# A change to a kernel

A Trainium2 kernel in raw Bass. Each change is traced through the code before it is run; then its result is given, and at the end why.

## The inputs

From the reference program:

~~~python
kernel_name = 'mk_xattn_ffn_d1_seqx_r8_e41e6f'
_drawn_inputs = setup_inputs
def setup_inputs(seed: int=0):
    np.random.seed(seed)
    _w = jnp.asarray
    def _rec_inputs():
        import jax
        import jax.numpy as jnp
        _rk = jax.random.key(seed)
        x = 7.22e-05 + 1 * jax.random.normal(jax.random.fold_in(_rk, 1), (32, 64, 256), jnp.float32)
        _lenS = 64 - jax.random.randint(jax.random.fold_in(_rk, 7), (32,), 0, max(1, 64 // 4) + 1, jnp.int32)
        _lenS2 = 64 - jax.random.randint(jax.random.fold_in(_rk, 8), (32,), 0, max(1, 64 // 4) + 1, jnp.int32)
        _ctx_2048P = jax.random.normal(jax.random.fold_in(_rk, 11), (32, 16, 256), jnp.float32)
        _ctx_2048c = jax.random.dirichlet(jax.random.fold_in(_rk, 511), 0.3 * jnp.ones((16,), jnp.float32), (32, 64))
        _ctx_2048t = jnp.einsum('bsk,bkd->bsd', _ctx_2048c, _ctx_2048P)
        _ctx_2048t = _ctx_2048t * jax.lax.rsqrt(jnp.mean(jnp.square(_ctx_2048t)) + 1e-12) * 0.953939
        ctx_2048 = 4.13588e-05 + 0.999923 * (_ctx_2048t + 0.3 * jax.random.normal(jax.random.fold_in(_rk, 611), (32, 64, 256), jnp.float32))
        return (x, ctx_2048)
    x, ctx_2048 = _rec_inputs()
    def _L0_xattn_setup():
        import jax, jax.numpy as jnp
        import numpy as np
        N_HEAD = 8
        key = jax.random.key(seed)
        k1, k2, k3 = jax.random.split(key, 3)
        b, d, m = (4, 128, 256)
        c, n = (128, 256)
        q = jax.random.normal(k1, (b, d, m), dtype=jnp.float32)
        k = jax.random.normal(k2, (d // d * b, d, n), dtype=jnp.float32).reshape(b, d, n)
        v = jax.random.normal(k3, (b, c, n), dtype=jnp.float32)
        return {'q': q, 'k': k, 'v': v}
    _L0_xattn_all = _L0_xattn_setup()
    _L0_xattn_in = {k: v for k, v in _L0_xattn_all.items() if k in ()}
    del _L0_xattn_all
    def _L0_ffn_setup():
        import jax, jax.numpy as jnp
        import numpy as np
        NUM_EXPERTS = 8
        TOP_K = 2
        EMB = 256
        MLP = 512
        B, S = (4, 128)
        key = jax.random.key(seed)
        ks = jax.random.split(key, 5)
        scale_x = 1.0
        return {'x': jax.random.normal(ks[0], (B, S, EMB), dtype=jnp.float32), 'gate_kernel': jax.random.normal(ks[1], (EMB, NUM_EXPERTS), dtype=jnp.float32) / np.sqrt(EMB), 'w0_kernel': jax.random.normal(ks[2], (NUM_EXPERTS, EMB, MLP), dtype=jnp.float32) / np.sqrt(EMB), 'w1_kernel': jax.random.normal(ks[3], (NUM_EXPERTS, EMB, MLP), dtype=jnp.float32) / np.sqrt(EMB), 'wo_kernel': jax.random.normal(ks[4], (NUM_EXPERTS, MLP, EMB), dtype=jnp.float32) / np.sqrt(MLP)}
    _L0_ffn_all = _L0_ffn_setup()
    _L0_ffn_in = {k: v for k, v in _L0_ffn_all.items() if k in ('gate_kernel', 'w0_kernel', 'w1_kernel', 'wo_kernel')}
    del _L0_ffn_all
    return {'x': x, 'ctx_2048': ctx_2048, 'L0_ffn_gate_kernel': _L0_ffn_in['gate_kernel'], 'L0_ffn_w0_kernel': _L0_ffn_in['w0_kernel'], 'L0_ffn_w1_kernel': _L0_ffn_in['w1_kernel'], 'L0_ffn_wo_kernel': _L0_ffn_in['wo_kernel']}
def setup_inputs(seed=0):
    import zlib
    import numpy as np
    out = dict(_drawn_inputs(seed))
    spreads = {}
    factors = {}
    for name, (base, spread) in spreads.items():
        noise = np.random.default_rng([zlib.crc32(name.encode()), seed]).standard_normal(out[name].shape)
        drawn = base * np.exp(spread * noise) if base else spread * noise
        out[name] = jnp.asarray(drawn.astype(out[name].dtype))
    for name, factor in factors.items():
        out[name] = (out[name] * factor).astype(out[name].dtype)
    return out
~~~

## The kernel

This version passes the check below. Parts that the changes do not touch are left out, as marked.

~~~python
import concourse.bass as bass
from concourse import mybir
from contextlib import ExitStack
def xattn_ffn_kernel(nc, x, ctx_in, gate_w, w0, w1, wo, out):
    f32 = mybir.dt.float32
    f16 = mybir.dt.float16
    bf16 = mybir.dt.bfloat16
    i32 = mybir.dt.int32
    u32 = mybir.dt.uint32
    ALU = mybir.AluOpType
    ACT = mybir.ActivationFunctionType
    AX = mybir.AxisListType
    P = 128
    B, S, M = x.shape
    HD = 8
    T = B * S // P
    ST = T // 2
    G = P // HD
    PAIRS = G // 2
    EPS = 1e-5
    SCALE = float(HD) ** -0.5
    QPARTS, KPARTS = 2, 3
    HR = QPARTS * KPARTS * HD
    MXP = 2
    ROWS = HR + MXP
    IMG = 64 + HR
# ... lines 27 to 29 left out
    STEPS = T * PAIRS
    PTN = 8
    EXPS = 3
    BW = 64
    SLOT_OF_Q = (1, 3, 2, 0)
    WINDOW = ((9, 36), (45, 63), (18, 45), (0, 9))
    E, _, F = w0.shape
# ... lines 37 to 55 stand in the diff
    for p in range(PAIRS):
        slots["k", p] = len(slots)
        slots["q", p] = len(slots)
    for i in range(-LEAD, STEPS):
        t, p = i // PAIRS, i % PAIRS
        if i >= 0:
            slots["exp", i, 0] = len(slots)
            slots["exp", i, 1] = len(slots)
        if p == TURN and 0 <= t + 1 < T:
            slots["max", t + 1] = len(slots)
        if (t, p) in v_at:
            slots["v", v_at[t, p]] = len(slots)
        if (t, p) in rows_at:
# ... lines 69 to 77 stand in the diff
        def sb(name, shape, dt=f32):
            return ctx.enter_context(nc.sbuf_tensor(name, shape, dt))
        def sem(name):
            return ctx.enter_context(nc.semaphore(name))
        def tile_of(a, t):
            rows = a.rearrange("b r m -> (b r) m")[P * t:P * t + P]
            return rows.rearrange("(p hd) m -> hd p m", p=PAIRS)
        x_rows = x.rearrange("(s u c) r m -> s (c r) u m", u=2, c=2)
        q_img = nc.dram_tensor("q_img", [3, IMG, PAIRS * 2 * M], f16).ap()
# ... lines 87 to 103 left out
        ident = sb("ident", [P, P])
        identh = sb("identh", [P, P], f16)
# ... lines 106 to 117 left out
        K = [sb(f"K{i}", [P, PAIRS, 2, M], bf16) for i in range(3)]
# ... lines 119 to 123 left out
        pvs = sb("pvs", [P, 2, 2, M])
# ... lines 125 to 127 left out
        num = sb("num", [P, 2, M])
        xn = sb("xn", [P, 2, M])
        zero = sb("zero", [1, M])
        mone = sb("mone", [P, T])
        tri = sb("tri", [P, P], f16)
        ones = sb("ones", [P, P], f16)
        iota_e = sb("iota_e", [P, E])
        iota_s = sb("iota_s", [P, P], f16)
        iota_t = sb("iota_t", [P, NT], f16)
        token1 = sb("token1", [P, T], f16)
        spare = sb("spare", [P, T, E], f16)
        spare_own = sb("spare_own", [P, E], f16)
        spare_any = sb("spare_any", [E, 1], f16)
        spare_diag = sb("spare_diag", [E, E], f16)
        spare_of = sb("spare_of", [P, E])
        expert_c = sb("expert_c", [P, NT])
        pad_of = sb("pad_of", [P, NT])
# ... lines 145 to 147 left out
        top = K[2][:, 0, 0].bitcast(f32).rearrange("p (t e) -> p t e", e=E)
        first = pt.rearrange("p s u m -> p (s u m)").bitcast(f16)
# ... lines 150 to 156 left out
        topi = K[2][:, 1, 0].bitcast(u32).rearrange("p (t e) -> p t e", e=E)
        chosen = sb("chosen", [P, TOPK, T])
        gap = sb("gap", [P, T])
        e2 = sb("e2", [P, T])
        norm = sb("norm", [P, T])
# ... lines 162 to 168 stand in the diff
        unperm = sb("unperm", [P, 2, P])
        stats3 = sb("stats3", [P, 4, 6])
# ... lines 171 to 180 stand in the diff
        past_end = num.rearrange("p u m -> p (u m)")[:, 0:NT * E].rearrange("p (i e) -> p i e", e=E)
        expert_f = sb("expert_f", [P, NT])
        expert_of = sb("expert_of", [P, NT], i32)
        tok = sb("tok", [P, NT])
# ... lines 185 to 190 stand in the diff
        onehot_s = K[0].rearrange("p j u m -> p (j u m)").bitcast(f16).rearrange("p (k t s) -> p k t s", k=TOPK, t=T)
        rest = q_sb.rearrange("p t m -> p (t m)").bitcast(f16)
        n_oh = TOPK * T * NT
        onehot_t = rest[:, 0:n_oh].rearrange("p (k t i) -> p k t i", k=TOPK, t=T)
        told = rest[:, n_oh:(1 + PAY) * n_oh].rearrange("p (c k t i) -> p c k t i", c=PAY, k=TOPK, t=T)
# ... lines 196 to 201 left out
        max_ps = [ctx.enter_context(nc.psum_tensor(f"max_ps{i}", [P, 2, 2, M], f32)) for i in range(2)]
        ring_ps = [ctx.enter_context(nc.psum_tensor(f"ring_ps{i}", [P, 2, M], f32)) for i in range(EXPS)]
        pv_ps = ctx.enter_context(nc.psum_tensor("pv_ps", [P, 2, M], f32))
        y_ps = [pv_ps, ring_ps[2]]
# ... lines 206 to 231 left out
        max_read = sem("max_read")
# ... lines 233 to 250 left out
        x2l_done = sem("x2l_done")
# ... lines 252 to 257 left out
        weights_done = sem("weights_done")
# ... lines 259 to 270 left out
        top_done = sem("top_done")
        gap_done = sem("gap_done")
        tables = sem("tables")
        norm_in = sem("norm_in")
        norm_done = sem("norm_done")
# ... lines 276 to 285 stand in the diff
        x_turned = sem("x_turned")
        xT_done = sem("xT_done")
        h0_full = sem("h0_full")
        h1_full = sem("h1_full")
# ... lines 290 to 296 left out
        spare_done = sem("spare_done")
        spare_turned = sem("spare_turned")
        diag_done = sem("diag_done")
        block = ctx.enter_context(nc.Block())
        def bank(key):
            return ring_ps[slots[key] % EXPS]
# ... lines 303 to 307 left out
        def flat(a):
            return a.rearrange("p u m -> p (u m)")
        class Slots:
# ... lines 311 to 314 left out
            def at(self, d):
# ... lines 316 to 329 left out
        def _(sp):
# ... lines 331 to 345 left out
            def load_qk(g):
                if g >= 3:
                    sp.wait_ge(ring_full, slots["exp", PAIRS * (2 * (g - 3) + 2) - 1, 1] + 1)
# ... lines 349 to 356 left out
            def load_max(t):
                sp.wait_ge(ring_read, slots["max", t] + 1)
# ... lines 359 to 365 left out
            def store_last_rows(n):
                i = n - (ST - 2)
                sp.wait_ge(ln3_done, i + 1)
                if i == 0:
                    sp.dma_start(xrow_rows[ST - 2], last[0][:, 2]).then_inc(rowl_out, 16)
                    sp.dma_start(xacc_rows[ST - 2], last[0][:, 0]).then_inc(x2l_out, 16)
                else:
                    u = i - 1
                    sp.dma_start(xrow_rows[ST - 1][:, u, :], normed_last[2 + u]).then_inc(rowl_out, 16)
                    sp.dma_start(xacc_rows[ST - 1][:, u, :], x2_last[2 + u]).then_inc(x2l_out, 16)
            def store_acc(s):
                sp.wait_ge(pv_read, 2 * s + 2)
                sp.dma_start(acc[s].rearrange("r f n -> r (f n)"),
                             pvs.rearrange("p f u m -> p (f u m)")).then_inc(acc_out, 16)
# ... lines 380 to 387 left out
            def load_num(s):
# ... lines 389 to 395 left out
                sp.dma_start(xn[:, :, :], x_rows[s]).then_inc(num_in, 16)
# ... lines 397 to 399 left out
            def load_rb(s):
# ... lines 401 to 403 left out
                sp.dma_start(rb.rearrange("p u m -> p (u m)"),
                             rden[s][:, None, :].broadcast_to([G, HD, 2 * M])).then_inc(num_in, 16)
# ... lines 406 to 455 left out
        def _(g):
# ... lines 457 to 562 left out
            for q in range(4):
                o = (HD + 1) * (q % 3)
                to = slice(32 * q, 32 * q + 32)
# ... lines 566 to 596 left out
            g.wait_ge(norm_in, 1)
            g.tensor_tensor(norm[:, :], norm[:, :], mone[:, :], ALU.pow).then_inc(norm_done, 1)
# ... lines 599 to 605 left out
            def scatter(sl):
# ... lines 607 to 609 left out
                g.indirect_dma_start(xacc, bass.IndirectOffsetOnAxis(ap=sidx[sl.par][:, 0:1], axis=0), y_sb[sl.par],
                                     None, compute_op=ALU.add).then_inc(y_out, 16)
# ... lines 612 to 625 left out
        def _(a):
            def evac_v(g):
                ps = flat(bank(("v", g))).rearrange("p (b x) -> p b x", x=32)
# ... lines 629 to 631 left out
                a.wait_ge(ring_full, slots["v", g] + 1)
# ... lines 633 to 635 left out
            def evac_stack(which, p, stack):
                a.wait_ge(ring_full, slots[which, p] + 1)
# ... lines 638 to 646 left out
            def evac_rows(m):
                w = len(unit_tiles[m]) * M
                a.wait_ge(ring_full, slots["rows", m] + 1)
                a.activation(gT.rearrange("p k t -> p (k t)")[:, 0:w], flat(bank(("rows", m)))[:, 0:w],
                             ACT.Copy).then_inc(ring_read, 1)
            def evac_logits(m):
                a0, n = unit_tiles[m][0], len(unit_tiles[m])
                a.wait_ge(ring_full, slots["logits", m] + 1)
                a.activation(lgs[:, a0:a0 + n, :], bank(("logits", m))[:, 0:n, 0:E], ACT.Copy).then_inc(ring_read, 1)
            def exp(i, h):
# ... lines 657 to 659 left out
                a.wait_ge(ring_full, slots[key] + 1)
                a.activation(pt[:, (2 * i + h) % PTN, :, :], bank(key)[:, :, :], ACT.Exp, scale=SCALE).then_inc(ring_read, 1)
            def evac_pv(t):
# ... lines 663 to 667 left out
                a.activation(pvs[:, :, t % 2, :], pv_ps[:, :, :], ACT.Copy).then_inc(pv_read, 1)
# ... lines 669 to 691 left out
            for i in range(STEPS):
# ... lines 693 to 698 left out
                    evac_max(t + 1)
                if (t, p) in v_at:
                    evac_v(v_at[t, p])
                if (t, p) in rows_at:
                    evac_rows(rows_at[t, p])
# ... lines 704 to 714 stand in the diff
                if sl.has(-2):
                    a.wait_ge(h1_full, sl.t - 1)
                a.activation(xT[sl.par], ring_ps[1][:, 0, :], ACT.Copy).then_inc(xT_done, 1)
            def evac_inter(sl):
                a.wait_ge(inter_turned, sl.t + 1)
                if sl.has(-2):
                    a.wait_ge(y_full, sl.t - 1)
                a.activation(interT[sl.par], flat(ring_ps[0]), ACT.Copy).then_inc(interT_done, 1)
            evac_x(Slots(0, 0))
            def experts(sl):
                if sl.has(-1):
                    evac_inter(sl.at(-1))
                if sl.has(0):
# ... lines 728 to 730 left out
                    a.activation(sil[sl.par], flat(max_ps[sl.par][:, 0]), ACT.Silu).then_inc(sil_done, 1)
                if sl.has(1):
                    evac_x(sl.at(1))
            run_slots(a, experts)
        @block.vector
        def _(v):
# ... lines 737 to 743 left out
            def ln1_close(a, b):
# ... lines 745 to 749 left out
                v.tensor_scalar(veps[:, a:b], mv[:, a:b, 1], EPS, None, ALU.add).then_inc(veps_done, 1)
# ... lines 751 to 753 left out
            def ln1_bias(a, b, n):
                v.wait_ge(rstd_done, n)
                v.scalar_tensor_tensor(nbias[:, a:b], mv[:, a:b, 0], -1.0, rstd[:, a:b],
                                       op0=ALU.mult, op1=ALU.mult).then_inc(nbias_done, 1)
# ... lines 758 to 762 left out
            for t in range(2):
                v.tensor_scalar(q_sb[:, t, :], q_sb[:, t, :], mv[:, t, 0:1], rstd[:, t:t + 1],
                                ALU.subtract, ALU.mult).then_inc(qn_done, 1)
# ... lines 766 to 768 left out
            v.tensor_tensor(qpart0[:, 1], q_sb[:, 0:2, :], qpart0[:, 0], ALU.subtract).then_inc(q_split, 1)
# ... lines 770 to 773 left out
            def reduce(n):
                t, p = n // PAIRS, n % PAIRS
                v.wait_ge(max_full, n + 1)
                v.tensor_reduce(mx[:, t % 2, :, :, p].rearrange("q mt h -> q h mt"), max_ps[n % 2][:, :, :, :],
                                axis=AX.X, op=ALU.max).then_inc(max_read, 1)
            def parts(t):
                b = t % 2
                v.wait_ge(max_read, PAIRS * (t + 1))
                if t >= 2:
                    v.wait_ge(ring_full, slots["max", t - 2] + 1)
                v.tensor_scalar(mp[:, b, :, :, 0, :], mx[:, b, :, :, :], -1.0 / MXSCALE, None,
                                ALU.mult).then_inc(mp_chain, 1)
                v.wait_ge(mp_chain, t + 1)
                v.scalar_tensor_tensor(mp[:, b, :, :, 1, :], mx[:, b, :, :, :], -1.0 / MXSCALE, mp[:, b, :, :, 0, :],
                                       op0=ALU.mult, op1=ALU.subtract).then_inc(mp_done, 1)
            def rows_stats(m):
# ... lines 790 to 793 left out
                if m > 0:
                    v.wait_ge(ln2_done, m)
                for u in range(2):
                    v.bn_aggr(mv2[:, u, :], stats2[:, u, :]).then_inc(ln2, 1)
# ... lines 798 to 803 stand in the diff
                for t in tiles:
# ... lines 805 to 816 stand in the diff
                    v.wait_ge(rd_out, s * 16)
                v.reciprocal(rd[:, :], den[:, :]).then_inc(rd_done, 1)
            for i in range(-LEAD, STEPS - LEAD):
                t, p = i // PAIRS, i % PAIRS
# ... lines 821 to 828 left out
                elif n == PAIRS:
                    v.memset(pv_ps[:, :, :], 0.0).then_inc(pv_fill, 1)
# ... lines 831 to 834 left out
                if t >= 4 and t % 2 == 0 and p == 7:
                    rows_stats((t - 4) // 2)
            links = [0]
            def then(op):
# ... lines 839 to 858 stand in the diff
                then(v.tensor_tensor(inv, ps[:, 0, 0, :], inv, ALU.mult))
                if i < 2:
                    v.wait_ge(xg_in, 16)
                else:
                    v.wait_ge(xl_in, 16)
                v.tensor_tensor(x2_i, inv, x2_i, ALU.add).then_inc(x2l_done, 1)
                v.wait_ge(x2l_done, i + 1)
            def stats_last(x, a):
# ... lines 867 to 871 left out
                v.tensor_scalar(veps3[:, a:a + n], mv3[:, a:a + n, 1], EPS, None, ALU.add).then_inc(veps3_done, 1)
            def norm_last(out, x, a, n):
                v.wait_ge(rstd3_done, n)
                for i in range(len(x)):
                    last_op = v.tensor_scalar(out[i], x[i], mv3[:, a + i, 0:1], rstd3[:, a + i:a + i + 1],
                                              ALU.subtract, ALU.mult)
                last_op.then_inc(ln3_done, 1)
# ... lines 879 to 886 stand in the diff
            residual_last(0)
# ... lines 888 to 918 stand in the diff
            shift = 1
            while shift < E:
                then(v.tensor_tensor(ends[1 - end][:, lead_e:], ends[end][:, lead_e:],
# ... lines 922 to 952 stand in the diff
            then(v.tensor_copy(tok[:, :], pv_ps[:, 0, 0:NT]))
# ... lines 954 to 979 stand in the diff
                                 iota_e[:, None, :].broadcast_to([P, NT, E]), ALU.is_equal))
            then(v.tensor_tensor(past_end[:, :, :], past_end[:, :, :],
                                 spare_of[:, None, :].broadcast_to([P, NT, E]), ALU.mult))
            then(v.tensor_reduce(pad_of[:, :], past_end[:, :, :], axis=AX.X, op=ALU.add))
            then(v.tensor_scalar(pad_of[:, :], pad_of[:, :], 1.0, None, ALU.max))
            then(v.scalar_tensor_tensor(empty[:, :], tok[:, :], 0.0, pad_of[:, :], op0=ALU.is_equal, op1=ALU.mult))
            then(v.scalar_tensor_tensor(row_of[:, :], tok[:, :], -1.0, empty[:, :], op0=ALU.add, op1=ALU.add))
            def experts(sl):
                if sl.has(2):
                    next_gather(sl.at(2))
                if sl.has(0):
# ... lines 991 to 994 left out
                    v.tensor_tensor(inter[sl.par], sil[sl.par], flat(max_ps[sl.par][:, 1]), ALU.mult).then_inc(inter_done, 1)
                if sl.peeled and sl.t == 1:
                    v.wait_ge(weights_full, 1)
                    then(v.tensor_copy(wlow[:, :], y_ps[1][:, 1, NT:2 * NT]))
# ... lines 999 to 1005 stand in the diff
                    if sl.has(-3):
                        v.wait_ge(y_out, (done.t - 1) * 16)
                    v.tensor_copy(sidx[done.par][:, :], row_of[:, bass.ds(done.t, 1)])
                    v.tensor_scalar(y_sb[done.par], y_ps[done.par][:, 0, :], wslot[:, bass.ds(done.t, 1)], None,
                                    ALU.mult).then_inc(y_done, 1)
            run_slots(v, experts)
        @block.tensor
        def _(pe):
            def scores_max(n):
                t, p = n // PAIRS, n % PAIRS
                g, u = t // 2, t % 2
                if g == 0 and u == 0:
                    pe.wait_ge(ring_read, slots["q", p] + 1)
                if p == 0 and u == 0 and g > 0:
                    pe.wait_ge(qk_in[g % 3], ((g - 1) // 3 + 1 if g % 3 == 0 else g // 3 + 1) * 64)
                if n >= 2:
                    pe.wait_ge(max_read, n - 1)
                for mt in range(2):
                    for h in range(2):
                        r = 64 * h
                        last = nc.tensor.matmul(max_ps[n % 2][:, h, mt, :],
                                                lhsT=Q[g % 3][r:r + HR, p, u, mt * P:(mt + 1) * P],
                                                rhs=K[g % 3][r:r + HR, p, u, :], start=True, stop=True)
                last.then_inc(max_full, 1)
            def free_ring(key):
                n = slots[key]
                if n >= EXPS:
                    pe.wait_ge(ring_read, n - EXPS + 1)
            def make_v(g):
# ... lines 1035 to 1038 left out
                ps = flat(bank(("v", g)))
                for u in range(2):
                    for nt in range(2):
                        i = 2 * u + nt
                        last = nc.tensor.matmul(ps[:, i * P:(i + 1) * P], lhsT=c_sb[:, 2 * g + u, nt * P:(nt + 1) * P],
                                                rhs=perm[:, :], start=True, stop=True)
                last.then_inc(ring_full, 1)
            def make_stack(p):
                for which, parts, b0, n in (("k", kpart0, 0, KPARTS), ("q", qpart0, KPARTS, QPARTS)):
                    free_ring((which, p))
                    if p == 0:
                        pe.wait_ge(k_split if which == "k" else q_split, 1)
                    for b in range(n):
                        last = nc.tensor.matmul(flat(bank((which, p)))[0:IMG, :], lhsT=pick[:, b0 + b, p, :],
                                                rhs=parts[:, b].rearrange("p u m -> p (u m)"), start=(b == 0), stop=(b == n - 1))
                    last.then_inc(ring_full, 1)
            def turn_max(t):
                free_ring(("max", t))
                pe.wait_ge(mp_done, t + 1)
                for mt in range(2):
                    last = nc.tensor.transpose(bank(("max", t))[0:2 * MXP * PAIRS, 0, 64 * mt:64 * mt + 64].bitcast(f16),
                                               mp[:, t % 2, mt].rearrange("p h r j -> p (h r j)"), identh[:, :])
                last.then_inc(ring_full, 1)
            def turn_rows(m):
                free_ring(("rows", m))
                n = len(unit_tiles[m])
                if m < ST - 2:
                    rows_of = [normed[:, u, :] for u in range(n)]
                    pe.wait_ge(ln2_done, m + 1)
                else:
                    rows_of = [normed_last[t - (T - 4)] for t in unit_tiles[m]]
                    pe.wait_ge(ln3_done, m - (ST - 2) + 1)
                for u in range(n):
                    for k in range(KC):
                        last = nc.tensor.transpose(bank(("rows", m))[:, u, k * P:(k + 1) * P], rows_of[u][:, k * P:(k + 1) * P],
                                                   ident[:, :])
                last.then_inc(ring_full, 1)
            def unpermute(i):
# ... lines 1077 to 1090 stand in the diff
                if m == 0:
                    pe.wait_ge(gate_in, 16)
                for u in range(len(unit_tiles[m])):
                    for k in range(KC):
                        last = nc.tensor.matmul(bank(("logits", m))[:, u, 0:E], lhsT=gT[:, 2 * u + k, :], rhs=gate_sb[:, k, :],
                                                start=(k == 0), stop=(k == KC - 1))
                last.then_inc(ring_full, 1)
            def scores_exp(i):
# ... lines 1099 to 1105 left out
                for nt in range(2):
                    for h in range(2):
                        r = 64 * h
                        last = nc.tensor.matmul(bank(("exp", i, h))[:, nt, :],
                                                lhsT=K[g % 3][r:r + ROWS, p, u, nt * P:(nt + 1) * P],
                                                rhs=Q[g % 3][r:r + ROWS, p, u, :], start=True, stop=True)
                        if nt == 1:
                            last.then_inc(ring_full, 1)
            def pv(t, q, nt):
                if nt == 0:
                    pe.wait_ge(ring_read, slots["exp", PAIRS * t + 2 * q + 1, 1] + 1)
                    if q == 0 and t > 0:
                        pe.wait_ge(pv_read, t)
                for j in range(4):
                    lhsT = vblock(t, nt, j, q)
                    rows = WINDOW[q][1] - WINDOW[q][0]
                    last = nc.tensor.matmul(pv_ps[32 * j:32 * j + rows, q // 3, :], lhsT=lhsT,
                                            rhs=pt[:, (4 * q + j) % PTN, nt, :],
                                            start=(nt == 0 and q in (0, 3)), stop=(nt == 1 and q in (2, 3)))
                last.then_inc(pv_full, 1)
# ... lines 1126 to 1128 left out
            for i in range(-LEAD, STEPS):
# ... lines 1130 to 1138 left out
                if i + LEAD < STEPS:
# ... lines 1140 to 1147 left out
                    pv(t, (p - 2) // 2, p % 2)
                if p == 0 and t > 0:
                    pv(t - 1, 3, 0)
                    pv(t - 1, 3, 1)
                if (t, p) in rows_at:
# ... lines 1153 to 1185 stand in the diff
                    pe.wait_ge(xT_done, sl.t)
                for k in range(KC):
                    last = nc.tensor.transpose(ring_ps[1][:, 0, k * P:(k + 1) * P], gx[sl.par][:, k * P:(k + 1) * P],
                                               ident[:, :])
                last.then_inc(x_turned, 1)
            def turn_inter(sl):
                pe.wait_ge(inter_done, sl.t + 1)
                if sl.has(-1):
                    pe.wait_ge(interT_done, sl.t)
                for k in range(FC):
                    last = nc.tensor.transpose(flat(ring_ps[0])[:, k * P:(k + 1) * P], inter[sl.par][:, k * P:(k + 1) * P],
# ... lines 1197 to 1208 stand in the diff
                return pe.value_load(expert_of[0:1, bass.ds(sl.t, 1)])
            def weight(w, e, n, k):
                return w[:, bass.ds(e * n + k, 1), :].rearrange("p o m -> p (o m)")
            def hidden(sl, e):
                pe.wait_ge(xT_done, sl.t + 1)
                if sl.has(-2):
                    pe.wait_ge(inter_done, sl.t - 1)
                for w, bank_of, full in ((w0_sb, 0, h0_full), (w1_sb, 1, h1_full)):
                    for k in range(KC):
                        last = nc.tensor.matmul(flat(max_ps[sl.par][:, bank_of]), lhsT=xT[sl.par][:, k * P:(k + 1) * P],
                                                rhs=weight(w, e, KC, k), start=(k == 0), stop=(k == KC - 1))
                    last.then_inc(full, 1)
            def output(sl, e):
# ... lines 1222 to 1226 left out
                for k in range(FC):
                    last = nc.tensor.matmul(y_ps[sl.par][:, 0, :], lhsT=interT[sl.par][:, k * P:(k + 1) * P],
                                            rhs=weight(wo_sb, e, FC, k), start=(k == 0), stop=(k == FC - 1))
                last.then_inc(y_full, 1)
            pe.wait_ge(slots_done, 1)
            turn_x(Slots(0, 0))
            pe.wait_ge(w_in, W_LOADS * 16)
            def experts(sl):
                e = expert(sl) if sl.has(0) else None
                e_before = expert(sl.at(-1)) if sl.has(-1) else None
# ... lines 1237 to 1264 left out
~~~

## The check

Each version is built for the chip and then run in the instruction-level simulator with its race detector on. The run must end, and the outputs must be finite and agree with the reference within bounds. A version can fail by a data race, a semaphore race, a deadlock, NaN or inf, wrong values, a read of memory that it has not written, or a refusal by the build. The simulator fills memory that was never written with NaN and refuses most reads of bytes that still belong to an earlier tile.

## Change 1, to the kernel above

~~~diff
--- before.py
+++ after.py
@@ -37,19 +37,22 @@
     TOPK = 2
     KC, FC = M // P, F // P
     NT = B * S * TOPK // P + E - 1
-    PAY = 3
+    PAY = 2
     WSCALE = 2.0 ** 12
     W_LOADS = 3 * E
     UNITS = ST + 1
     unit_tiles = [(2 * m, 2 * m + 1) for m in range(ST - 1)] + [(T - 2,), (T - 1,)]
     rows_at = {(2 * m + 5, 6): m for m in range(ST - 3)}
     logits_at = {(2 * m + 6, 0): m for m in range(ST - 3)}
-    rows_at[T - 1, 3] = ST - 3
-    logits_at[T - 1, 5] = ST - 3
-    rows_at[T - 1, 6] = ST - 2
+    rows_at[T - 1, 1] = ST - 3
+    logits_at[T - 1, 2] = ST - 3
+    rows_at[T - 1, 3] = ST - 2
+    logits_at[T - 1, 4] = ST - 2
+    unperm_at = {(T - 2, 1): 0, (T - 2, 4): 1, (T - 1, 2): 2}
+    rank_sets = (range(T - 8), range(T - 8, T - 2), range(T - 2, T))
+    ranks_at = {(T - 1, 0): 0, (T - 1, 7): 1}
     V_EARLY = 3
     v_at = {(2 * g - 4, 5): g for g in range(V_EARLY, ST)}
-    tile_order = [t for tiles in unit_tiles for t in tiles]
     slots = {}
     for g in range(V_EARLY):
         slots["v", g] = len(slots)
@@ -69,9 +72,8 @@
             slots["rows", rows_at[t, p]] = len(slots)
         if (t, p) in logits_at:
             slots["logits", logits_at[t, p]] = len(slots)
-    for n in range(ST - 2, UNITS):
-        if n > ST - 2:
-            slots["rows", n] = len(slots)
+    for n in range(ST - 1, UNITS):
+        slots["rows", n] = len(slots)
         slots["logits", n] = len(slots)
     ctx = ExitStack()
     with ctx:
@@ -162,7 +164,8 @@
         wts = sb("wts", [P, TOPK, T])
         pay = sb("pay", [P, PAY, TOPK, T], f16)
         counts = res.rearrange("p u m -> p (u m)").rearrange("p (a t e) -> p a t e", a=4, t=T)
-        A, cnt, before_t = counts[:, 0:TOPK], counts[:, 2], counts[:, 3]
+        A, before_t = counts[:, 0:TOPK], counts[:, 3]
+        cnt = counts[:, 2].rearrange("p t e -> p (t e)").bitcast(f16)[:, 0:T * E].rearrange("p (t e) -> p t e", e=E)
         last = [a.rearrange("p j u m -> p (j u m)").bitcast(f32).rearrange("p (a u m) -> p a u m", a=n, u=2)
                 for a, n in ((K[2][:, 2:PAIRS], 3), (Q[2][:, 0:6], 3))]
         x2_last, inv_last, normed_last = ([last[i // 2][:, a, i % 2, :] for i in range(4)] for a in range(3))
@@ -171,10 +174,10 @@
         mv3 = sb("mv3", [P, 4, 2])
         veps3 = sb("veps3", [P, 4])
         rstd3 = sb("rstd3", [P, 4])
-        rowcount = sb("rowcount", [P, E], f16)
+        total = sb("total", [P, E])
+        token1f = sb("token1f", [P, T])
         tiles_i = sb("tiles_i", [P, 2, E], i32)
         ends = [sb(f"ends{i}", [P, E // 2 + E]) for i in range(2)]
-        base = sb("base", [P, E])
         slot = sb("slot", [P, TOPK, T])
         slot_i = sb("slot_i", [P, 2, TOPK, T], i32)
         slot_f = sb("slot_f", [P, 2, TOPK, T])
@@ -185,6 +188,7 @@
         empty = sb("empty", [P, NT])
         row_of = sb("row_of", [P, NT])
         wlow = sb("wlow", [P, NT])
+        rtok = sb("rtok", [P, NT])
         wslot = sb("wslot", [P, NT])
         gidx = [sb(f"gidx{i}", [P, 1], u32) for i in range(2)]
         sidx = [sb(f"sidx{i}", [P, 1], u32) for i in range(2)]
@@ -276,10 +280,13 @@
         e2_done = sem("e2_done")
         count_done = sem("count_done")
         ranks_full = sem("ranks_full")
+        ranks_read = sem("ranks_read")
+        rows_picked = sem("rows_picked")
+        spare_full = sem("spare_full")
+        spare_read = sem("spare_read")
         chain = sem("chain")
         told_done = sem("told_done")
         told_full = sem("told_full")
-        slots_full = sem("slots_full")
         slots_done = sem("slots_done")
         gidx_done = sem("gidx_done")
         gx_in = [sem(f"gx_in{i}") for i in range(2)]
@@ -704,11 +711,10 @@
                 if (t, p) in logits_at:
                     evac_logits(logits_at[t, p])
             evac_pv(T - 1)
-            for m in range(ST - 2, UNITS):
-                if m > ST - 2:
-                    evac_rows(m)
+            for m in range(ST - 1, UNITS):
+                evac_rows(m)
                 evac_logits(m)
-            a.wait_ge(gap_done, 5)
+            a.wait_ge(gap_done, 4)
             a.activation(e2[:, :], gap[:, :], ACT.Exp).then_inc(e2_done, 1)
             def evac_x(sl):
                 a.wait_ge(x_turned, sl.t + 1)
@@ -798,6 +804,7 @@
                 v.wait_ge(ln2, m * 4 + 4)
                 v.tensor_scalar(veps2[:, :], mv2[:, 0:2, 1], EPS, None, ALU.add).then_inc(veps2_done, 1)
             tops = [0]
+            chosen_sets = [0]
             def choose(m, tiles):
                 a0, a1 = tiles[0], tiles[-1] + 1
                 v.wait_ge(ring_read, slots["logits", m] + 1)
@@ -805,12 +812,14 @@
                     v.max(top[:, t, :], lgs[:, t, :]).then_inc(top_chain, 1)
                 tops[0] += len(tiles)
                 v.wait_ge(top_chain, tops[0])
-                v.tensor_tensor(gap[:, a0:a1], top[:, a0:a1, 1], top[:, a0:a1, 0], ALU.subtract).then_inc(gap_done, 1)
                 for t in tiles:
                     v.max_index(topi[:, t, :], top[:, t, :], lgs[:, t, :]).then_inc(top_chain, 1)
                 tops[0] += len(tiles)
                 v.wait_ge(top_chain, tops[0])
                 v.tensor_copy(chosen[:, :, a0:a1], topi[:, a0:a1, 0:TOPK].rearrange("p u k -> p k u")).then_inc(top_done, 1)
+                v.tensor_tensor(gap[:, a0:a1], top[:, a0:a1, 1], top[:, a0:a1, 0], ALU.subtract).then_inc(gap_done, 1)
+                chosen_sets[0] += 1
+                v.wait_ge(top_done, chosen_sets[0])
             def recip(s):
                 v.wait_ge(den_in, (s + 1) * 64)
                 if s > 0:
@@ -839,20 +848,37 @@
                 links[0] += 1
                 op.then_inc(chain, 1)
                 v.wait_ge(chain, links[0])
-            def count(m, tiles):
-                v.wait_ge(top_done, m)
+            def count(m):
+                tiles = rank_sets[m]
                 a, n = tiles[0], len(tiles)
                 then(v.tensor_tensor(A[:, :, a:a + n], chosen[:, :, a:a + n, None].broadcast_to([P, TOPK, n, E]),
                                      iota_e[:, None, None, :].broadcast_to([P, TOPK, n, E]), ALU.is_equal))
-                then(v.tensor_tensor(cnt[:, a:a + n], A[:, 0, a:a + n], A[:, 1, a:a + n], ALU.add))
-                for t in tiles:
-                    at = tile_order.index(t)
-                    if at + 1 < T:
-                        then(v.tensor_tensor(before_t[:, tile_order[at + 1]], before_t[:, t], cnt[:, t], ALU.add))
-                    else:
-                        v.tensor_tensor(rowcount[:, :], before_t[:, t], cnt[:, t], ALU.add).then_inc(count_done, 1)
+                v.tensor_tensor(cnt[:, a:a + n], A[:, 0, a:a + n], A[:, 1, a:a + n], ALU.add).then_inc(count_done, 1)
+            def ranks(m):
+                tiles = rank_sets[m]
+                a, n = tiles[0], len(tiles)
+                to = slice(a, a + n)
+                v.wait_ge(ranks_full, m + 1)
+                ps = max_ps[1][:, m % 2].rearrange("p u m -> p (u m)")
+                in_tile, of_tile = (ps[:, b:b + n * E].rearrange("p (t e) -> p t e", e=E) for b in (0, P))
+                for j, t in enumerate(tiles):
+                    then(v.tensor_tensor(before_t[:, t + 1] if t + 1 < T else total[:, :], before_t[:, t], of_tile[:, j], ALU.add))
+                v.tensor_tensor(before_t[:, to], before_t[:, to], in_tile, ALU.add).then_inc(ranks_read, 1)
+                v.wait_ge(ranks_read, m + 1)
+                prod = num.rearrange("p u m -> p (u m)")[:, 0:TOPK * n * E].rearrange("p (k t e) -> p k t e", k=TOPK, e=E)
+                then(v.tensor_tensor(prod, A[:, :, to], before_t[:, None, to].broadcast_to([P, TOPK, n, E]), ALU.mult))
+                then(v.tensor_reduce(slot[:, :, to], prod, axis=AX.X, op=ALU.add))
+                then(v.tensor_copy(slot_i[:, 0, :, to], slot[:, :, to]))
+                then(v.tensor_scalar(slot_i[:, 1, :, to], slot_i[:, 0, :, to], P - 1, None, ALU.bitwise_and))
+                then(v.tensor_copy(slot_f[:, 0, :, to], slot_i[:, 1, :, to]))
+                then(v.tensor_tensor(slot[:, :, to], slot[:, :, to], slot_i[:, 1, :, to], ALU.subtract))
+            def onehots(m):
+                for k in range(TOPK):
+                    for t in rank_sets[m]:
+                        v.tensor_scalar(onehot_s[:, k, t, :], iota_s[:, :], slot_f[:, 0, k, t:t + 1], token1f[:, t:t + 1],
+                                        ALU.is_equal, ALU.mult).then_inc(told_done, 1)
             def residual_last(i):
-                ps, x2_i, inv = max_ps[i % 2], x2_last[i], inv_last[i]
+                ps, x2_i, inv = max_ps[0], x2_last[i], inv_last[i]
                 v.wait_ge(unperm_full, 2 * i + 1)
                 then(v.reciprocal(inv, ps[:, 1, 0, :]))
                 v.wait_ge(unperm_full, 2 * i + 2)
@@ -879,8 +905,7 @@
             v.wait_ge(tables, 7)
             v.wait_ge(k_split, ST)
             then(v.memset(before_t[:, 0], 0.0))
-            for k in range(TOPK):
-                then(v.tensor_copy(pay[:, 0, k, :], token1[:, :]))
+            then(v.tensor_copy(token1f[:, :], token1[:, :]))
             lead_e = E // 2
             for i in range(2):
                 then(v.memset(ends[i][:, 0:lead_e], 0.0))
@@ -888,31 +913,26 @@
             rows_stats(ST - 3)
             residual_last(1)
             stats_last(x2_last[0:2], 0)
-            choose(ST - 5, range(T - 8))
+            choose(ST - 5, rank_sets[0])
+            count(0)
             norm_last(normed_last[0:2], x2_last[0:2], 0, 1)
-            count(1, range(T - 8))
+            ranks(0)
+            onehots(0)
             residual_last(2)
             stats_last(x2_last[2:3], 2)
-            choose(ST - 3, range(T - 8, T - 4))
+            choose(ST - 2, rank_sets[1])
+            count(1)
             norm_last(normed_last[2:3], x2_last[2:3], 2, 2)
-            count(2, range(T - 8, T - 4))
-            choose(ST - 2, unit_tiles[ST - 2])
-            count(3, unit_tiles[ST - 2])
+            ranks(1)
             residual_last(3)
             stats_last(x2_last[3:4], 3)
             choose(ST - 1, unit_tiles[ST - 1])
             norm_last(normed_last[3:4], x2_last[3:4], 3, 3)
-            count(4, unit_tiles[ST - 1])
+            onehots(1)
             choose(ST, unit_tiles[ST])
-            count(5, unit_tiles[ST])
-            v.wait_ge(e2_done, 1)
-            v.tensor_scalar(norm[:, :], e2[:, :], 1.0, None, ALU.add).then_inc(norm_in, 1)
-            then(v.scalar_tensor_tensor(spare[:, :, :], cnt[:, :, :], 0.0,
-                                        token1[:, :, None].broadcast_to([P, T, E]), op0=ALU.is_equal, op1=ALU.mult))
-            v.tensor_reduce(spare_own[:, :], spare.rearrange("p t e -> p e t"), axis=AX.X, op=ALU.max).then_inc(spare_done, 1)
-            v.wait_ge(ranks_full, 1)
-            before, total = y_ps[1][:, 0, 0:E], y_ps[1][:, 0, E:2 * E]
-            then(v.tensor_scalar(tiles_i[:, 0], total, float(P - 1), None, ALU.add))
+            count(2)
+            ranks(2)
+            then(v.tensor_scalar(tiles_i[:, 0], total[:, :], float(P - 1), None, ALU.add))
             then(v.tensor_scalar(tiles_i[:, 1], tiles_i[:, 0], P - 1, None, ALU.bitwise_and))
             then(v.tensor_tensor(ends[0][:, lead_e:], tiles_i[:, 0], tiles_i[:, 1], ALU.subtract))
             end = 0
@@ -922,31 +942,22 @@
                                      ends[end][:, lead_e - shift:lead_e + E - shift], ALU.add))
                 end = 1 - end
                 shift *= 2
-            then(v.tensor_tensor(base[:, :], ends[end][:, lead_e - 1:lead_e + E - 1], before, ALU.add))
-            then(v.tensor_tensor(before_t[:, :, :], before_t[:, :, :], base[:, None, :].broadcast_to([P, T, E]), ALU.add))
-            then(v.tensor_tensor(A[:, :, :, :], A[:, :, :, :], before_t[:, None, :, :].broadcast_to([P, TOPK, T, E]), ALU.mult))
-            then(v.tensor_reduce(slot[:, :, :], A[:, :, :, :], axis=AX.X, op=ALU.add))
-            then(v.tensor_copy(slot_i[:, 0], slot[:, :, :]))
-            then(v.tensor_scalar(slot_i[:, 1], slot_i[:, 0], P - 1, None, ALU.bitwise_and))
-            then(v.tensor_tensor(slot_f[:, 1], slot[:, :, :], slot_i[:, 1], ALU.subtract))
+            base = ends[end][:, lead_e - 1:lead_e + E - 1]
+            then(v.tensor_tensor(A[:, :, :, :], A[:, :, :, :], base[:, None, None, :].broadcast_to([P, TOPK, T, E]), ALU.mult))
+            then(v.tensor_reduce(slot_f[:, 1], A[:, :, :, :], axis=AX.X, op=ALU.add))
+            then(v.tensor_tensor(slot_f[:, 1], slot_f[:, 1], slot[:, :, :], ALU.add))
             v.wait_ge(x2_out, (ST - 2) * 16)
             v.wait_ge(pv_full, T * 8)
-            then(v.tensor_copy(slot_f[:, 0], slot_i[:, 1]))
             for k in range(TOPK):
-                then(v.tensor_tensor(onehot_t[:, k], slot_f[:, 1, k, :, None].broadcast_to([P, T, NT]),
-                                     iota_t[:, None, :].broadcast_to([P, T, NT]), ALU.is_equal))
-            def tell(c, k):
-                return v.tensor_tensor(told[:, c, k], onehot_t[:, k], pay[:, c, k, :, None].broadcast_to([P, T, NT]), ALU.mult)
-            for k in range(TOPK):
-                then(tell(0, k))
-            for k in range(TOPK):
-                for t in range(T):
-                    v.tensor_scalar(onehot_s[:, k, t, :], iota_s[:, :], slot_f[:, 0, k, t:t + 1], None,
-                                    ALU.is_equal).then_inc(told_done, 1)
-            v.wait_ge(spare_turned, 1)
-            then(v.tensor_reduce(spare_any[:, :], ring_ps[0][0:E, 0, 0:P // 2].bitcast(f16), axis=AX.X, op=ALU.max))
-            v.tensor_tensor(spare_diag[:, :], identh[0:E, 0:E], spare_any[:, 0:1].broadcast_to([E, E]),
-                            ALU.mult).then_inc(diag_done, 1)
+                v.tensor_tensor(onehot_t[:, k], slot_f[:, 1, k, :, None].broadcast_to([P, T, NT]),
+                                iota_t[:, None, :].broadcast_to([P, T, NT]), ALU.is_equal).then_inc(rows_picked, 1)
+                if k == 0:
+                    onehots(2)
+            v.wait_ge(e2_done, 1)
+            v.tensor_scalar(norm[:, :], e2[:, :], 1.0, None, ALU.add).then_inc(norm_in, 1)
+            then(v.scalar_tensor_tensor(spare[:, :, :], cnt[:, :, :], 0.0,
+                                        token1[:, :, None].broadcast_to([P, T, E]), op0=ALU.is_equal, op1=ALU.mult))
+            v.tensor_reduce(spare_own[:, :], spare.rearrange("p t e -> p e t"), axis=AX.X, op=ALU.max).then_inc(spare_done, 1)
             v.wait_ge(told_full, 1)
             for i in range(2):
                 v.tensor_scalar(gidx[i][:, :], pv_ps[:, 0, i:i + 1], float(ROW0 - 1), None, ALU.add).then_inc(gidx_done, 1)
@@ -954,26 +965,33 @@
             then(v.tensor_tensor(past_end[:, :, :], iota_t[:, :, None].broadcast_to([P, NT, E]),
                                  ends[end][:, None, lead_e:].broadcast_to([P, NT, E]), ALU.is_ge))
             then(v.tensor_reduce(expert_f[:, :], past_end[:, :, :], axis=AX.X, op=ALU.add))
-            then(v.tensor_scalar(expert_of[:, :], expert_f[:, :], float(E - 1), None, ALU.min))
-            v.wait_ge(slots_full, 1)
-            spare_ps = y_ps[1][:, 0, 2 * E:3 * E]
-            v.wait_ge(spare_done, 1)
-            v.scalar_tensor_tensor(spare_of[:, :], spare_own[:, :], 0.0, spare_ps, op0=ALU.is_equal,
-                                   op1=ALU.mult).then_inc(slots_done, 1)
+            v.tensor_scalar(expert_of[:, :], expert_f[:, :], float(E - 1), None, ALU.min).then_inc(slots_done, 1)
+            v.wait_ge(spare_turned, 1)
+            then(v.tensor_reduce(spare_any[:, :], ring_ps[0][0:E, 0, 0:P // 2].bitcast(f16), axis=AX.X, op=ALU.max))
+            v.tensor_tensor(spare_diag[:, :], identh[0:E, 0:E], spare_any[:, 0:1].broadcast_to([E, E]),
+                            ALU.mult).then_inc(diag_done, 1)
             v.wait_ge(norm_done, 1)
             then(v.tensor_scalar(wts[:, 0, :], norm[:, :], WSCALE, None, ALU.mult))
             then(v.tensor_tensor(wts[:, 1, :], wts[:, 0, :], e2[:, :], ALU.mult))
-            then(v.tensor_copy(pay[:, 1], wts[:, :, :]))
-            then(v.tensor_tensor(pay[:, 2], wts[:, :, :], pay[:, 1], ALU.subtract))
+            then(v.tensor_copy(pay[:, 0], wts[:, :, :]))
+            then(v.tensor_tensor(pay[:, 1], wts[:, :, :], pay[:, 0], ALU.subtract))
+            v.wait_ge(rows_picked, TOPK)
             for k in range(TOPK):
-                for c in range(1, PAY):
-                    tell(c, k).then_inc(weights_done, 1)
+                for c in range(PAY):
+                    v.tensor_tensor(told[:, c, k], onehot_t[:, k], pay[:, c, k, :, None].broadcast_to([P, T, NT]),
+                                    ALU.mult).then_inc(weights_done, 1)
+            v.wait_ge(spare_full, 1)
+            v.wait_ge(spare_done, 1)
+            v.scalar_tensor_tensor(spare_of[:, :], spare_own[:, :], 0.0, y_ps[1][:, 0, 2 * E:3 * E], op0=ALU.is_equal,
+                                   op1=ALU.mult).then_inc(spare_read, 1)
+            v.wait_ge(spare_read, 1)
             def next_gather(sl):
                 if sl.has(-2):
                     v.wait_ge(gx_in[sl.par], (sl.upto - 1) * 16)
                 v.tensor_scalar(gidx[sl.par][:, :], tok[:, bass.ds(sl.t, 1)], float(ROW0 - 1), None,
                                 ALU.add).then_inc(gidx_done, 1)
-            v.wait_ge(slots_done, 1)
+            then(v.tensor_scalar(rtok[:, :], tok[:, :], 1.0, None, ALU.max))
+            then(v.reciprocal(rtok[:, :], rtok[:, :]))
             then(v.tensor_tensor(spare_of[:, :], spare_of[:, :], spare_own[:, :], ALU.add))
             then(v.tensor_scalar(expert_c[:, :], expert_f[:, :], float(E - 1), None, ALU.min))
             then(v.tensor_tensor(past_end[:, :, :], expert_c[:, :, None].broadcast_to([P, NT, E]),
@@ -999,7 +1017,7 @@
                     v.scalar_tensor_tensor(wslot[:, :], y_ps[1][:, 1, 0:NT], 1.0, wlow[:, :], op0=ALU.mult,
                                            op1=ALU.add).then_inc(weights_read, 1)
                     v.wait_ge(weights_read, 1)
-                    then(v.tensor_scalar(wslot[:, :], wslot[:, :], 1.0 / WSCALE, None, ALU.mult))
+                    then(v.scalar_tensor_tensor(wslot[:, :], wslot[:, :], 1.0 / WSCALE, rtok[:, :], op0=ALU.mult, op1=ALU.mult))
                 if sl.has(-1):
                     done = sl.at(-1)
                     v.wait_ge(y_full, done.t + 1)
@@ -1077,14 +1095,31 @@
                 if i == 0:
                     pe.wait_ge(unperm_fill, 8)
                     pe.wait_ge(max_read, STEPS)
-                if i >= 2:
-                    pe.wait_ge(x2l_done, i - 1)
+                else:
+                    pe.wait_ge(x2l_done, i)
                 pe.wait_ge(pv_read, T - 4 + i + 1)
-                for which, to in ((1, 1), (0, 0)):
-                    for f, a, b in ((0, 0, 96), (1, 96, P)):
-                        last = nc.tensor.matmul(max_ps[i % 2][a:b, to, 0, :], lhsT=unperm[:, which, a:b], rhs=pvs[:, f, i % 2, :],
+                for which in (1, 0):
+                    for q in range(4):
+                        at = slice(32 * q, 32 * q + 32)
+                        last = nc.tensor.matmul(max_ps[0][at, which, 0, :], lhsT=unperm[:, which, at], rhs=pvs[:, q // 3, i % 2, :],
                                                 start=True, stop=True)
                     last.then_inc(unperm_full, 1)
+            def rank(m):
+                tiles = rank_sets[m]
+                if m == 0:
+                    pe.wait_ge(max_read, STEPS)
+                    pe.wait_ge(tables, 7)
+                if m >= 2:
+                    pe.wait_ge(ranks_read, m - 1)
+                pe.wait_ge(count_done, m + 1)
+                for b, with_ in ((0, tri), (P, ones)):
+                    last = nc.tensor.matmul(max_ps[1][:, m % 2].rearrange("p u m -> p (u m)")[:, b:b + len(tiles) * E],
+                                            lhsT=with_[:, :], rhs=cnt[:, tiles[0]:tiles[-1] + 1].rearrange("p t e -> p (t e)"),
+                                            start=True, stop=True)
+                last.then_inc(ranks_full, 1)
+            def keep_warm(n):
+                for _ in range(n):
+                    nc.tensor.matmul(flat(max_ps[1][:, 1]), lhsT=ident[:, :], rhs=flat(xn), start=True, stop=True)
             def logits(m):
                 free_ring(("logits", m))
                 pe.wait_ge(ring_read, slots["rows", m] + 1)
@@ -1153,33 +1188,35 @@
                     turn_rows(rows_at[t, p])
                 if (t, p) in logits_at:
                     logits(logits_at[t, p])
-                if (t, p) in ((T - 2, 3), (T - 2, 5), (T - 1, 4)):
-                    unpermute(((T - 2, 3), (T - 2, 5), (T - 1, 4)).index((t, p)))
+                if (t, p) in unperm_at:
+                    unpermute(unperm_at[t, p])
+                if (t, p) in ranks_at:
+                    rank(ranks_at[t, p])
             pv(T - 1, 3, 0)
             pv(T - 1, 3, 1)
             unpermute(3)
-            for m in range(ST - 2, UNITS):
-                if m > ST - 2:
-                    turn_rows(m)
+            for m in range(ST - 1, UNITS):
+                turn_rows(m)
                 logits(m)
             pe.wait_ge(ring_read, slots["logits", UNITS - 1] + 1)
-            pe.wait_ge(count_done, 1)
-            pe.wait_ge(tables, 7)
-            nc.tensor.matmul(y_ps[1][:, 0, 0:E], lhsT=tri[:, :], rhs=rowcount[:, :], start=True, stop=True)
-            nc.tensor.matmul(y_ps[1][:, 0, E:2 * E], lhsT=ones[:, :], rhs=rowcount[:, :],
-                             start=True, stop=True).then_inc(ranks_full, 1)
+            rank(2)
+            pe.wait_ge(ranks_read, 2)
+            keep_warm(3)
+            pe.wait_ge(told_done, TOPK * T)
+            for k in range(TOPK):
+                pe.wait_ge(rows_picked, k + 1)
+                for t in range(T):
+                    n = k * T + t
+                    last = nc.tensor.matmul(pv_ps[:, 0, 0:NT], lhsT=onehot_s[:, k, t, :], rhs=onehot_t[:, k, t, :],
+                                            start=(n == 0), stop=(n == TOPK * T - 1))
+            last.then_inc(told_full, 1)
             pe.wait_ge(spare_done, 1)
             nc.tensor.transpose(ring_ps[0][0:E, 0, 0:P // 2].bitcast(f16), spare_own[:, :], identh[:, :]).then_inc(spare_turned, 1)
-            for k in range(TOPK):
-                for t in range(T):
-                    n = k * T + t
-                    pe.wait_ge(told_done, n + 1)
-                    last = nc.tensor.matmul(pv_ps[:, 0, 0:NT], lhsT=onehot_s[:, k, t, :], rhs=told[:, 0, k, t, :],
-                                            start=(n == 0), stop=(n == TOPK * T - 1))
-            last.then_inc(told_full, 1)
+            keep_warm(1)
             pe.wait_ge(diag_done, 1)
             nc.tensor.matmul(y_ps[1][:, 0, 2 * E:3 * E], lhsT=ones[0:E, :], rhs=spare_diag[:, :],
-                             start=True, stop=True).then_inc(slots_full, 1)
+                             start=True, stop=True).then_inc(spare_full, 1)
+            keep_warm(2)
             def turn_x(sl):
                 pe.wait_ge(gx_in[sl.par], sl.upto * 16)
                 if sl.has(-1):
@@ -1197,12 +1234,13 @@
                                                ident[:, :])
                 last.then_inc(inter_turned, 1)
             def slot_weights():
-                pe.wait_ge(weights_done, TOPK * (PAY - 1))
+                pe.wait_ge(weights_done, TOPK * PAY)
+                pe.wait_ge(spare_read, 1)
                 for k in range(TOPK):
                     for t in range(T):
                         n = k * T + t
-                        last = nc.tensor.matmul(y_ps[1][:, 1, 0:(PAY - 1) * NT].rearrange("p (c i) -> p c i", c=PAY - 1),
-                                                lhsT=onehot_s[:, k, t, :], rhs=told[:, 1:PAY, k, t, :],
+                        last = nc.tensor.matmul(y_ps[1][:, 1, 0:PAY * NT].rearrange("p (c i) -> p c i", c=PAY),
+                                                lhsT=onehot_s[:, k, t, :], rhs=told[:, :, k, t, :],
                                                 start=(n == 0), stop=(n == TOPK * T - 1))
                 last.then_inc(weights_full, 1)
             def expert(sl):
~~~

### Trace

1. The diff in order.
- Constants: PAY 3 to 2; `rows_at`/`logits_at` for tile 15 move earlier; `unperm_at`, `rank_sets`, `ranks_at` are new; the slot tail starts at ST-1.
- Buffers: `cnt` becomes an f16 view in `res`; `rowcount` and `base` go; `total`, `token1f`, `rtok` arrive.
- Semaphores: `ranks_read`, `rows_picked`, `spare_full`, `spare_read` replace `slots_full`.
- ScalarE: the tail loop shrinks; `gap_done` 5 becomes 4.
- VectorE: `choose`, `count`, new `ranks` and `onehots`, `residual_last` on `max_ps[0]`, a reordered tail, and `rtok` folded into `wslot`.
- TensorE: `unpermute` by quadrant in `max_ps[0]`; `rank` and `keep_warm` in `max_ps[1]`; token, spare and weight matmuls change.

2. Numbers: T=16, ST=8, PAIRS=8, E=8, NT=39, UNITS=9, STEPS=128. `unit_tiles` 7 and 8 are (14,) and (15,). Rows 5, logits 5, rows 6, logits 6 sit at (15,1), (15,2), (15,3), (15,4). The slot tail is rows 7, logits 7, rows 8, logits 8, and the ScalarE and TensorE tails both run range(7, 9). Ring counts agree.

3. Do the choose calls cover every tile? Set 0 is tiles 0..7 and waits for logits 3 (tiles 6,7). Set 1 is 8..13 and waits for logits 6 (tiles 12,13). Then come 14 and 15. That is four `gap_done` increments, which matches `a.wait_ge(gap_done, 4)`.

4. Can the order of waits lock?
- VectorE: residual 0, rows_stats 5, residual 1, choose, count 0, norm_last 1, ranks 0, onehots 0, residual 2.
- TensorE: unpermute 0 at (14,1), unpermute 1 at (14,4) needing `x2l_done` 1, rank 0 at (15,0) needing `count_done` 1. Of TensorE's work listed here VectorE needs those unpermutes, and logits 3 from (12,0), to reach count 0.
- (15,1) rows 5 needs `ln2_done` 6, fed by rows_stats 5. (15,2) unpermute 2 needs `x2l_done` 2. (15,3) rows 6 needs `ln3_done` 1, which precedes ranks 0.
- (15,7) rank 1 needs `count_done` 2, after residual 2 and logits 6. Unpermute 3 needs `x2l_done` 3. Rows 7 needs `ln3_done` 2, signalled before ranks 1; rows 8 needs 3. Rank 2 needs count 3 and `ranks_read` 1.
No cycle appears.

5. Does unpermute 0 at step 113 find `max_read` at 128? `scores_max(127)` is issued at i = 127-LEAD, so LEAD must be at least 14. The definition of LEAD is among the left-out lines. The old place, 115, needed 12. This stays undecided. For pvs, tile 12 ends at (13,0), tile 13 at (14,0) and tile 14 at (15,0), so `pv_read` 13, 14, 15 can all be met.

6. Do the PSUM banks hold? `max_ps[1]` is two banks. Rank 0 and rank 2 use `[:, 0]`, rank 1 and `keep_warm` use `[:, 1]`. Rank 2 waits for `ranks_read` 1; `keep_warm` follows `ranks_read` 2. Both matmuls of a rank use start=True in one bank, at columns 0.. and 128..; the Trainium skill's PSUM page says a first matmul clears bits, not data, and neither accumulates, so both survive. In `max_ps[0]`, unpermute i waits for `x2l_done` i. While VectorE reads the reciprocal in `[:, 1]`, TensorE writes `[:, 0]`, another bank. The quadrant form writes partitions 32q..32q+31, and q//3 selects pvs half 1 only for q=3, the old 96..127 split.

7. Are the ranks right? ranks 0 sets `before_t[1..8]` from per-tile totals, then adds the in-tile prefix only to 0..7, so `before_t[8]` stays a clean base. Set 1 sets 9..14; set 2 sets 15 and then `total`. `tri` keeps its sense. `base` is a multiple of 128, so the low seven bits of the rank equal those of the full slot. `slot` keeps the high part, and A·base is added later with A still one-hot. `slot_f[:, 1]` is again the full slot less its low seven bits.

8. Is the token payload exact? `onehot_s` now holds tokens up to 2048, exact in f16. Multiplied by plain `onehot_t`, one term survives, giving `tok`. The weight matmul yields token × weight, and `rtok` = 1/max(tok, 1) undoes it; empty slots have weight 0. `told` uses both PAY parts, columns 0:78, and `wlow` reads 39:78. The two `tensor_scalar` pointer scalars are both f32.

9. Who owns `onehot_s` bytes when onehots 0 writes? They are K[0], last holding pair g=6 (tiles 12,13), read through step 111. Rank 0 is issued at 120, and its completion follows earlier matmuls, since matmuls complete in program order by the skill's TensorE page. The wait for `ranks_full` covers it. The `onehot_t` writes still follow `pv_full` 128 and `x2_out`.

10. Does `prod` in `num` collide? It takes 128 floats at most, after rows_stats 5. The wait for `x2_out` 96 used to precede the `past_end` use of the same buffer and now comes after ranks 0. If the x2 store reads `num`, that is a race; the store and the body of rows_stats are left out. The printed `residual_last` puts its sum into the x buffer, which by analogy is `xn`, but that proves nothing. Undecided.

11. Is `keep_warm` safe? `xn` was loaded and is no longer rewritten after rows_stats 5; `ident` is fp32 like the other operand. `hidden(1)` later overwrites that bank on the same engine with start=True.

12. Tail counts: `told_done` is 16+12+4 = 32, as TensorE waits. `rows_picked` is 2 and `weights_done` is 4 = TOPK*PAY. `e2_done` needs only the four gaps. TensorE issues tokens, then the spare transpose; VectorE signals `spare_done` before waiting for `told_full`. `slots_done` follows the chained copy of `tok` and precedes the wait for `spare_turned`, so neither engine blocks the other. `slot_weights` waits for `spare_read` before writing the bank of `y_ps[1]` that VectorE reads. `cnt` as f16 fits 128 elements in the 512-byte quarter; its read by `rank` follows `count_done`.

13. Space: `total`, `token1f` and `rtok` add a few hundred bytes at most, partly returned by `rowcount`, `base` and `pay`.

14. Weighing: the printed lines close every count and bank. Two places rest on unseen lines: LEAD for unpermute 0 and the owner of `num` before `x2_out`. The riskiest new access is the early write of K[0], closed by `v.wait_ge(ranks_full, m + 1)`. The forecast is a pass, with a race on `num` as the main alternative.

Verdict before the run: it passes the check (chance of passing: 66 in 100).

### Result

The version passed the check. It also gave the right result on a Trainium2 chip.

## Why change 1 passed

A near version failed with a data race:

~~~text
PsumBankConflict: PSUM bank conflict (core 0): PE WRITE(ring_ps2) and the earlier DVE READ(ring_ps2) both use PSUM bank 6, partitions 0-31, and nothing orders them: the earlier instruction is DVE instruction #420 and engine PE is only synchronized with DVE instructions through #419.
[cut]
~~~

From that version to this one:

~~~diff
--- before.py
+++ after.py
@@ -284,4 +284,5 @@
         rows_picked = sem("rows_picked")
         spare_full = sem("spare_full")
+        spare_read = sem("spare_read")
         chain = sem("chain")
         told_done = sem("told_done")
@@ -982,6 +983,7 @@
             v.wait_ge(spare_full, 1)
             v.wait_ge(spare_done, 1)
-            then(v.scalar_tensor_tensor(spare_of[:, :], spare_own[:, :], 0.0, y_ps[1][:, 0, 2 * E:3 * E], op0=ALU.is_equal,
-                                        op1=ALU.mult))
+            v.scalar_tensor_tensor(spare_of[:, :], spare_own[:, :], 0.0, y_ps[1][:, 0, 2 * E:3 * E], op0=ALU.is_equal,
+                                   op1=ALU.mult).then_inc(spare_read, 1)
+            v.wait_ge(spare_read, 1)
             def next_gather(sl):
                 if sl.has(-2):
@@ -1234,4 +1236,5 @@
             def slot_weights():
                 pe.wait_ge(weights_done, TOPK * PAY)
+                pe.wait_ge(spare_read, 1)
                 for k in range(TOPK):
                     for t in range(T):
~~~

The change drops the separate token payload and reorders the tail, so VectorE now signals the told products before it reads the spare result. `then_inc(weights_done, 1)` reaches `TOPK * PAY` = 4, and only afterwards does `scalar_tensor_tensor` read `y_ps[1][:, 0, 2 * E:3 * E]`. On TensorE, `slot_weights` waits for that same 4 and writes `y_ps[1][:, 1, 0:PAY * NT]`.

`y_ps[1]` is `ring_ps[2]`, shaped `[P, 2, M]` in f32: 2 × 256 × 4 = 2048 bytes, exactly one PSUM bank. Different columns therefore give no protection. `pe.wait_ge(spare_read, 1)`, fed by the increment on the read itself, orders the write.

The near version lacked both. Its message names a PE write of `ring_ps2` against the earlier DVE read #420, with PE synchronized only through #419. #419 is likely the last `weights_done` product, and #420 the spare read, whose increment there went to `chain`. The old kernel read the spare sum before it signalled `slots_done` and before the weight products, so `weights_done` covered it.

The rule is in the message and in the Trainium skill's PSUM page: two engines must be kept apart by bank and quadrant, not by address.

The trace in hindsight. The forecast was right. Step 12 decided it: "`slot_weights` waits for `spare_read` before writing the bank of `y_ps[1]` that VectorE reads". It did not work out that `weights_done` alone stops one instruction short, and step 14 ranked the K[0] write as riskier.

Recounted: 16 + 12 + 4 = 32 for `told_done`, 4 for `weights_done`, 78 weight columns, steps 115 and 113 for the old and new place of `unpermute(0)`.

Steps 5 and 10 rested on left-out lines. The pass settles both for the simulator: no deadlock from LEAD and no reported race on `num`. The right chip result agrees, without proving every order. Step 10's guess about `xn` stays unseen.

To carry over. When a PSUM read moves behind the increment that another engine's later write waits for, check that the write waits for an increment on the read itself, or on a later compute instruction or drain of the reading engine, even if the two touch different columns of one bank.
